# A change to a kernel

A Trainium2 kernel in raw Bass. Each change is traced through the code before it is run; then its result is given, and at the end why.

## The inputs

From the reference program:

~~~python
kernel_name = 'mk_seq_postln_d1_jaxref_r4_6d01df'
~~~

The reference program's inputs, by name, type and shape:

~~~text
L0_attn_x: float32 [16, 512, 256]
L0_attn_Wq: float32 [256, 256]
L0_attn_bq: float32 [256]
L0_attn_Wk: float32 [256, 256]
L0_attn_bk: float32 [256]
L0_attn_Wv: float32 [256, 256]
L0_attn_bv: float32 [256]
L0_attn_Wo: float32 [256, 256]
L0_attn_bo: float32 [256]
L0_ffn_wqkv: float32 [2, 256, 1536]
L0_ffn_q_scale: float32 [2, 64]
L0_ffn_k_scale: float32 [2, 64]
L0_ffn_wo: float32 [2, 512, 256]
L0_ffn_ln_g: float32 [2, 256]
L0_ffn_ln_b: float32 [2, 256]
L0_ffn_w1: float32 [2, 256, 1364]
L0_ffn_b1: float32 [2, 1364]
L0_ffn_w2: float32 [2, 682, 256]
L0_ffn_b2: float32 [2, 256]
~~~

## The kernel

This version passes the check below. Parts that the changes do not touch are left out, as marked.

~~~python
from contextlib import ExitStack
import numpy as np
import concourse.bass as bass
from concourse import mybir
F32 = mybir.dt.float32
F32R = mybir.dt.float32r
BF16 = mybir.dt.bfloat16
ACT = mybir.ActivationFunctionType
ALU = mybir.AluOpType
AX = mybir.AxisListType
P = 128
SEQS, SEQ, CH = 16, 512, 256
TILES = SEQ // P
CT = CH // P
HEADS, HDIM = 16, 16
JH = HEADS // CT
UNITS = TILES * TILES
EPS = 1e-5
TERMS = [(0, 0), (0, 1), (1, 0), (1, 1), (0, 2), (2, 0), (1, 2), (2, 1)]
def need(engine, sem, value):
    if not (isinstance(value, int) and value <= 0):
        engine.wait_ge(sem, value)
def lagged(n, u, lag, steps):
    return (n, 0, u - lag) if u >= lag else (n - 1, 1, u - lag + steps)
def exists(n):
    return not isinstance(n, int) or 0 <= n < SEQS
def less_at_of(ready_at, u):
# ... lines 28 to 34 stand in the diff
        return ctx.enter_context(nc.semaphore("a_" + name))
    def bank(name, shape=(P, 512)):
        return ctx.enter_context(nc.psum_tensor("a_" + name, list(shape), F32))
    wq, wk, wv, wo = (sb(n, [P, CT, CH]) for n in ("wq", "wk", "wv", "wo"))
    bq, bk = (sb(n, [P, CT]) for n in ("bq", "bk"))
    bv_rows, bo_row = sb("bv", [P, CH]), sb("bo", [1, CH])
    bo_terms, bo_rest, bo_rows = sb("bo_t", [1, 3, CH], BF16), sb("bo_r", [1, 2, CH]), sb("bo_b", [3, CH], BF16)
    ones_b = sb("ones_b", [3, P], BF16)
    x_tok = sb("x", [P, TILES, CH])
    x_res = [sb(f"xr{i}", [P, CH]) for i in range(2)]
    xT = sb("xT", [P, CT, SEQ])
    parts = [sb(f"parts{i}", [P, 3, CT, SEQ], BF16) for i in range(2)]
    qk8 = [[sb(f"{n}8{i}", [P, JH, CT, SEQ], BF16) for n in "qk"] for i in range(2)]
    v_pad = [sb(f"v{i}", [P, TILES, HEADS // 2, 64]) for i in range(2)]
    NE = 4
    probs = [sb(f"p{i}", [P, HEADS, P]) for i in range(NE)]
# ... lines 51 to 67 stand in the diff
    s_x = sem("x_loaded")
    s_xr = [sem(f"x_rows_loaded{i}") for i in range(2)]
    s_bo = sem("bias_terms")
    s_bor = sem("bias_rows")
    s_pz = sem("vpad_zeroed")
    s_pt = sem("proj_psum")
    s_xT = sem("xT_evacuated")
    s_part = sem("part")
    s_less = sem("less_part")
# ... lines 77 to 89 stand in the diff
    s_oT = sem("oT")
    s_Y = sem("Y")
    s_r = sem("resid")
    s_st = sem("stats_done")
    s_rs = sem("rstd")
    s_sh = sem("mean_shift")
    s_n = sem("normed")
    s_out = [sem(f"stored{i}") for i in range(2)]
    PACKED = 16 * 2 * len(TERMS)
    T_AT, V_AT, V_OUT_AT = 0, (12, 13, 14, 14), (14, 15)
# ... lines 100 to 106 stand in the diff
    block = ctx.enter_context(nc.Block())
    def sequences(engine, one):
        one(0, 0, 0)
        with engine.Fori(0, (SEQS - 4) // 2) as i:
            one(2 * i + 1, 1, i)
            one(2 * i + 2, 0, i + 1)
        for n in range(SEQS - 3, SEQS + 1):
            one(n, n % 2, n // 2)
    def part_count(n, i, part):
        return PARTS * 4 * n + ORDER.index((i, part)) + 1
    def less_count(n, i, part):
        return 8 * n + LESS.index((i, part)) + 1
    def parts_at(u):
        first = [(i, part) for i in range(4) if u == READY_AT[i] + 1 for part in range(2)]
        last = [(i, 2) for i in range(4) if u == READY_AT[i] + 2]
        return first[:1] + last + first[1:]
    def part_count_order():
        order = [(i, part) for u in range(UNITS) for i, part in parts_at(u)]
        return order
    ORDER = part_count_order()
    LESS = [(i, part) for u in range(UNITS) for i, part in less_at_of(READY_AT, u)]
    def units_of(n):
        return range(UNITS if exists(n) else LAST_LAG + 1)
    @block.sync
    def _(sp):
        def load_x(n):
            sp.dma_start(x_tok[:], x_in[bass.ts(n, 1), :, :].rearrange("a (t p) c -> p (a t) c", p=P)
                         ).then_inc(s_x, 16)
        def load_rows(n, qt):
            need(sp, s_r, TILES * n + qt - 1)
            sp.dma_start(x_res[qt % 2][:], x_in[bass.ts(n, 1), qt * P:(qt + 1) * P, :].rearrange("a p c -> p (a c)")
                         ).then_inc(s_xr[qt % 2], 16)
# ... lines 139 to 162 left out
        def one(n, par, r):
            for u in units_of(n):
                if u == X_AT and exists(n) and exists(n + 2):
                    sp.wait_ge(s_pt, 8 * (n + 1) + CT)
                    load_x(n + 2)
                if u % TILES == TILES - 1 and exists(n):
                    load_rows(n, u // TILES)
                if u in PACK_AT and exists(n) and exists(n + 1):
                    pack(n + 1, 1 - par, PACK_AT.index(u))
                nn, back, uu = lagged(n, u, 9, UNITS)
                if uu % TILES == TILES - 1 and exists(nn):
# ... lines 174 to 178 left out
        for i in range(2):
            sp.wait_ge(s_out[i], 16 * SEQS * TILES // 2)
# ... lines 181 to 183 left out
    def _(pool):
        def sum_heads(n, u):
            U = UNITS * n + u
            e = probs[u % NE]
            need(pool, s_zt, 2 * U)
            pool.wait_ge(s_exp, 4 * U + 4)
            nc.gpsimd.tensor_tensor(z8[:], e[:, 0:8], e[:, 8:16], ALU.add).then_inc(s_zt, 1)
            pool.wait_ge(s_zt, 2 * U + 1)
            need(pool, s_z, U - 3)
            nc.gpsimd.tensor_tensor(z4[u % 4][:], z8[:, 0:4], z8[:, 4:8], ALU.add).then_inc(s_zt, 1)
        def normalise(n, u):
            e = probs[u % NE][:, DVE_HEADS:]
            pool.wait_ge(s_zi, UNITS * n + u + 1)
            nc.gpsimd.tensor_tensor(e, e, zinv[u % 2][:].unsqueeze(1).to_broadcast([P, HEADS - DVE_HEADS, P]),
                                    ALU.mult).then_inc(s_pp, 1)
        def rstd_of(n, qt):
            m = TILES * n + qt
            pool.wait_ge(s_st, 3 * m + 3)
            need(pool, s_n, m - 1)
            nc.gpsimd.tensor_tensor(rstd[qt % 2][:], vareps[qt % 2][:], half[:, 0:1], ALU.pow).then_inc(s_rs, 1)
        nc.gpsimd.memset(ones_b[:], 1.0).then_inc(s_pz, 1)
        for i in range(2):
            nc.gpsimd.memset(v_pad[i][:], 0.0).then_inc(s_pz, 1)
        def one(n, par, r):
            for u in units_of(n):
                nn, back, uu = lagged(n, u, 3, UNITS)
                if exists(nn):
                    normalise(nn, uu)
                if exists(n):
                    sum_heads(n, u)
                nn, back, uu = lagged(n, u, 7, UNITS)
                if uu % TILES == TILES - 1 and exists(nn):
                    rstd_of(nn, uu // TILES)
        sequences(pool, one)
    @block.scalar
    def _(act):
        def evacuate_xT(n):
            for ct in range(CT):
                act.wait_ge(s_pt, 8 * n + ct + 1)
                nc.scalar.activation(xT[:, ct], B[ct][:], ACT.Copy).then_inc(s_xT, 1)
        def part_of_qk(n, i, part):
            which, ot = divmod(i, CT)
            if part == 0:
                act.wait_ge(s_pt, 8 * n + 3 + i)
            else:
# ... lines 229 to 234 stand in the diff
            part_of_qk(0, i, part)
        def normalise_rows(nn, qt):
            m = TILES * nn + qt
            act.wait_ge(s_sh, m + 1)
            need(act, s_out[qt % 2], 16 * (2 * nn + qt // 2))
            nc.scalar.activation(normed[qt % 2][:], resid[qt % 2][:], ACT.Identity, bias=shift[qt % 2][:, 0:1],
                                 scale=rstd[qt % 2][:, 0:1]).then_inc(s_n, 1)
        def one(n, par, r):
            for u in units_of(n):
                if exists(n):
                    U = UNITS * n + u
                    need(act, s_av, U - NE + 1)
                    for b in range(4):
# ... lines 248 to 253 stand in the diff
                for i, part in parts_now[:-1]:
                    part_of_qk(n + 1, i, part)
                nn, back, uu = lagged(n, u, 3, UNITS)
                if uu % TILES == TILES - 1 and exists(nn):
                    qt = uu // TILES
                    act.wait_ge(s_av, UNITS * nn + uu + 1)
                    need(act, s_Y, TILES * nn + qt - 1)
                    nc.scalar.activation(oT[qt % 2][:], O[:, 0:CT], ACT.Copy).then_inc(s_oT, 1)
                for i, part in parts_now[-1:]:
                    part_of_qk(n + 1, i, part)
                nn, back, uu = lagged(n, u, 9, UNITS)
                if uu % TILES == TILES - 1 and exists(nn):
                    normalise_rows(nn, uu // TILES)
        sequences(act, one)
    @block.vector
    def _(dve):
        def evacuate_v(n, par, j):
            need(dve, s_av, UNITS * (n - 1))
            dve.wait_ge(s_pt, 8 * n + 7 + j)
            src = B[j][:].rearrange("p (t h e d) -> p t h e d", t=2, e=2, d=HDIM)
            bias = bv_rows[:].rearrange("p (h e d) -> p h e d", e=2, d=HDIM)
            for e in range(2):
                last = nc.vector.tensor_tensor(
                    v_pad[par][:, 2 * j:2 * j + 2, :, 48 * e:48 * e + HDIM], src[:, :, :, e],
                    bias[:, :, e].unsqueeze(1).to_broadcast([P, 2, HEADS // 2, HDIM]), ALU.add)
            last.then_inc(s_vv, 1)
        dve.wait_ge(s_w, 16 * 8)
        rest = [bo_row[0:1], bo_rest[0:1, 0], bo_rest[0:1, 1]]
        for t in range(3):
            if t:
                dve.wait_ge(s_bo, 2 * t - 1)
                nc.vector.tensor_tensor(rest[t], rest[t - 1], bo_terms[0:1, t - 1], ALU.subtract).then_inc(s_bo, 1)
                dve.wait_ge(s_bo, 2 * t)
            nc.vector.tensor_copy(bo_terms[0:1, t], rest[t]).then_inc(s_bo, 1)
        dve.wait_ge(s_pz, 3)
        evacuate_v(0, 0, 0)
        evacuate_v(0, 0, 1)
        def one(n, par, r):
# ... lines 292 to 314 stand in the diff
                    dve.wait_ge(s_xr[qt % 2], 16 * (2 * nr + qt // 2 + 1))
                    need(dve, s_n, TILES * nr + qt - 1)
                    nc.vector.tensor_tensor(resid[qt % 2][:], Y, x_res[qt % 2][:], ALU.add).then_inc(s_r, 1)
# ... lines 318 to 324 stand in the diff
                nn, back, uu = lagged(n, u, 8, UNITS)
                if uu % TILES == TILES - 1 and exists(nn):
                    qt = uu // TILES
                    m = TILES * nn + qt
                    dve.wait_ge(s_rs, m + 1)
                    need(dve, s_n, m - 1)
                    nc.vector.tensor_scalar(shift[qt % 2][:], mv[qt % 2][:, 0:1], rstd[qt % 2][:, 0:1], -1.0,
                                            ALU.mult, ALU.mult).then_inc(s_sh, 1)
                nn, back, uu = lagged(n, u, 7, UNITS)
                if uu % TILES == TILES - 1 and exists(nn):
                    qt = uu // TILES
                    m = TILES * nn + qt
                    dve.wait_ge(s_st, 3 * m + 1)
                    nc.vector.memset(carrier[:], 0.0)
                    nc.vector.bn_aggr(mv[qt % 2][:], stats[:]).then_inc(s_st, 1)
                    dve.wait_ge(s_st, 3 * m + 2)
                    nc.vector.tensor_scalar(vareps[qt % 2][:], mv[qt % 2][:, 1:2], EPS, None, ALU.add).then_inc(s_st, 1)
                nn, back, uu = lagged(n, u, 6, UNITS)
                if uu % TILES == TILES - 1 and exists(nn):
                    m = TILES * nn + uu // TILES
                    dve.wait_ge(s_r, m + 1)
                    nc.vector.bn_stats(stats[:], resid[uu // TILES % 2][:]).then_inc(s_st, 1)
                if u in V_OUT_AT and exists(n) and exists(n + 1):
                    evacuate_v(n + 1, 1 - par, V_OUT_AT.index(u))
        sequences(dve, one)
    @block.tensor
    def _(pe):
        def piece_free(n, piece):
            if piece < 2:
                need(pe, s_vv, 2 * n - 1 + piece)
            elif piece < 4:
                pe.wait_ge(s_xT, 2 * n + piece - 1)
            else:
                pe.wait_ge(s_part, part_count(n, piece - 4, PARTS - 1))
        def transpose_x(n):
            for ct in range(CT):
                piece_free(n, ct)
                for t in range(TILES):
                    last = nc.tensor.transpose(B[ct][:, t * P:(t + 1) * P], x_tok[:, t, ct * P:(ct + 1) * P], ident[:])
# ... lines 364 to 373 left out
                last.then_inc(s_pt, 1)
        def less_part(n, i, part):
            which, ot = divmod(i, CT)
            pe.wait_ge(s_part, part_count(n, i, part))
            nc.tensor.matmul(B[ot][:], minus_identb[:], parts[which][:, part, ot], start=False, stop=True,
                             skip_group_check=True).then_inc(s_less, 1)
        def project_v(n, tile, k):
            j, t = divmod(tile, 2)
            if t == 0 and k == 0:
                piece_free(n, 6 + j)
            last = nc.tensor.matmul(B[j][:, t * CH:(t + 1) * CH], xT[:, k, tile * P:(tile + 1) * P], wv[:, k],
                                    start=(k == 0), stop=(k == CT - 1), skip_group_check=True)
            if t == 1 and k == CT - 1:
                last.then_inc(s_pt, 1)
        def output(n, uu):
            qt = uu // TILES
            m = TILES * n + qt
            pe.wait_ge(s_oT, m + 1)
            nc.tensor.matmul(Y, ones_b[:], bo_rows[:], start=True, stop=False, skip_group_check=True)
            for k in range(CT):
                last = nc.tensor.matmul(Y, oT[qt % 2][:, k], wo[:, k], start=False, stop=(k == CT - 1),
                                        skip_group_check=True)
            last.then_inc(s_Y, 1)
        def scores_bank(n, par, r, u, b):
            U = UNITS * n + u
            if u == 0 and b == 0:
                for of in s_pack[par]:
                    pe.wait_ge(of, PACKED * (r + 1))
            qt, kt = u // TILES, u % TILES
            q8, k8 = qk8[par]
            need(pe, s_exp, 4 * U - 3 + b)
            for h in range(4 * b, 4 * b + 4):
# ... lines 406 to 412 stand in the diff
            for b in range(4):
                nc.tensor.matmul(S[:, 4 * b:4 * b + 4], identr[:],
                                 negmax[u % 2][:].unsqueeze(1).to_broadcast([P, 4, P]),
                                 start=False, stop=True, skip_group_check=True).then_inc(s_sub, 1)
        def times_v(nn, uu, pn, part):
            qt, kt = uu // TILES, uu % TILES
            t, e = divmod(part, 2)
            if part == 0:
                if kt == 0:
                    need(pe, s_oT, TILES * nn + qt)
                pe.wait_ge(s_p, UNITS * nn + uu + 1)
                if uu == 0:
                    pe.wait_ge(s_vv, 2 * nn + 2)
            if part == 2 * (DVE_HEADS // JH):
                pe.wait_ge(s_pp, UNITS * nn + uu + 1)
            for g in range(4):
                last = nc.tensor.matmul(
                    O[32 * g:32 * g + 32, t], v_pad[pn][:, kt, 4 * t + g, 32 * e:32 * e + 32],
                    probs[uu % NE][:, JH * t + 2 * g + e], start=(kt == 0 and t == 0 and e == 0),
                    stop=(kt == TILES - 1 and e == 1 and t == 1), tile_position=(0, 32 * g),
                    skip_group_check=True)
            if part == 3:
                last.then_inc(s_av, 1)
        def sum_z(nn, uu):
            U = UNITS * nn + uu
# ... lines 438 to 444 stand in the diff
        pe.wait_ge(s_x, 16)
        transpose_x(0)
        for i in range(4):
            for k in range(CT):
                project_qk(0, i, k)
            for part in range(PARTS - 1):
                less_part(0, i, part)
        for tile in range(TILES):
            for k in range(CT):
                project_v(0, tile, k)
        pe.wait_ge(s_bor, 16 * 3)
        for b in range(4):
            scores_bank(0, 0, 0, 0, b)
        def one(n, par, r):
            for u in units_of(n):
                ahead = exists(n) and exists(n + 1)
                if exists(n):
                    less_max(UNITS * n + u, u)
                nn, _, uu = lagged(n, u, 2, UNITS)
                if exists(nn):
                    nr, _, ur = lagged(n, u, 5, UNITS)
                    if ur % TILES == TILES - 1 and exists(nr):
                        pe.wait_ge(s_r, TILES * nr + ur // TILES + 1)
                    sum_z(nn, uu)
                for b in range(4):
                    if exists(n) and u < UNITS - 1:
                        scores_bank(n, par, r, u + 1, b)
                    elif ahead:
                        scores_bank(n + 1, 1 - par, r + par, 0, b)
                lesses = less_at_of(READY_AT, u) if ahead else []
                for i, part in lesses:
                    if part == 1:
                        less_part(n + 1, i, part)
                nn, back, uu = lagged(n, u, 3, UNITS)
                if exists(nn):
                    for part in range(4):
                        times_v(nn, uu, par if not back else 1 - par, part)
                for i, part in lesses:
                    if part == 0:
                        less_part(n + 1, i, part)
                nn, _, uu = lagged(n, u, 4, UNITS)
                if uu % TILES == TILES - 1 and exists(nn):
                    output(nn, uu)
                if ahead:
                    if u == T_AT:
                        pe.wait_ge(s_x, 16 * (n + 2))
                        transpose_x(n + 1)
                    for i in range(4):
                        for k in range(CT):
                            if QK_AT[i][k] == u:
                                project_qk(n + 1, i, k)
                    for tile in range(TILES):
                        for k in range(CT):
                            if V_AT[tile] == u:
                                project_v(n + 1, tile, k)
        sequences(pe, one)
def make_constants(nc, ctx):
    def sb(name, shape, dtype=F32):
# ... lines 503 to 525 stand in the diff
LHEADS, LDIM = 8, 64
INNER = LHEADS * LDIM
HID = int(CH * 4 * 2 / 3)
CHUNKS = -(-HID // P)
HC = -(-HID // CHUNKS)
LAST = HID - (CHUNKS - 1) * HC
ALL_SEQS = LAYERS * SEQS
ALL_TILES = ALL_SEQS * TILES
MASKED = -1e30
PAIRS = INNER // P
IH = INNER // P
def layer_of(n):
    return n // SEQS
def load_layer(nc, ctx, tag):
    def sb(name, shape, dtype=F32):
        return ctx.enter_context(nc.sbuf_tensor(f"w{tag}_" + name, shape, dtype))
    return {"o": sb("o", [P, IH, CH]), "w2": sb("w2", [P, CHUNKS, CH]),
            "b1": sb("b1", [P, 2, CHUNKS]), "ln_g": sb("g", [P, CT]), "ln_b": sb("b", [P, CT])}
LAYER_LOADS = 7
SPLITS = [("wqkv", 0), ("w1", 0), ("wqkv", 1), ("w1", 1)]
def load_raw(engine, stage, w, j, sem):
    name, layer = SPLITS[j]
    src = w[name][layer].rearrange("(k p) o -> p k o", p=P)
    engine.dma_start(stage[:, :, 0:src.shape[-1]], src).then_inc(sem, 16)
def start_layer_loads(engine, dst, w, layer, sem):
    full = (CHUNKS - 1) * HC
    def load(out, src):
        engine.dma_start(out, src).then_inc(sem, 16)
    load(dst["o"][:], w["wo2"][layer].rearrange("(k p) o -> p k o", p=P))
    load(dst["w2"][0:HC, 0:CHUNKS - 1], w["w2"][layer, 0:full].rearrange("(k p) o -> p k o", p=HC))
    load(dst["w2"][0:LAST, CHUNKS - 1], w["w2"][layer, full:HID])
    load(dst["w2"][LAST:LAST + 1, CHUNKS - 1], w["b2"][layer:layer + 1])
    load(dst["b1"][0:HC], w["b1"][layer])
    for name in ("ln_g", "ln_b"):
        load(dst[name][:], w[name][layer])
def layers(nc, ctx, x_a, x_b, y_out, w, W, raw, consts):
    ident, half, identb = consts["ident"], consts["minus_half"], consts["identb"]
    def sb(name, shape, dtype=F32):
        return ctx.enter_context(nc.sbuf_tensor("b_" + name, shape, dtype))
    def sem(name):
        return ctx.enter_context(nc.semaphore("b_" + name))
    def bank(name, shape=(P, 512)):
        return ctx.enter_context(nc.psum_tensor("b_" + name, list(shape), F32))
# ... lines 569 to 611 left out
    X = [bank(f"X{i}") for i in range(3)]
    SB = bank("S", (P, 4, 2 * P))
    M = bank("M")
    F = [bank(f"F{i}", (P, 2, 2 * P)) for i in range(2)]
# ... lines 616 to 638 left out
    s_S = sem("scores")
# ... lines 640 to 672 left out
    def split_at(n, w_):
        return {(0, 2): 1, (SEQS - 1, 2): 2, (SEQS, 3): 3}.get((n, w_)) if isinstance(n, int) else None
# ... lines 675 to 679 left out
    def gated(engine, unit, n, w_, t):
        h, _, m = output_half(n, w_)
# ... lines 682 to 686 left out
        unit.tensor_tensor(a_sb[h][0:HC, 0:CHUNKS - 1, cols], a_sb[h][0:HC, 0:CHUNKS - 1, cols],
                           g_sb[h][0:HC, 0:CHUNKS - 1, cols], ALU.mult)
        unit.tensor_tensor(a_sb[h][0:LAST, CHUNKS - 1, cols], a_sb[h][0:LAST, CHUNKS - 1, cols],
                           g_sb[h][0:LAST, CHUNKS - 1, cols], ALU.mult).then_inc(s_um[t], 1)
# ... lines 691 to 694 left out
    def sequences(engine, one):
        def peeled(n):
            one(n, n % 2, n // 2, lambda d: (n + d) // SEQS)
        for n in range(4):
            peeled(n)
        for layer, first, end in ((0, 4, SEQS - 2), (1, SEQS + 2, 2 * SEQS - 2)):
# ... lines 701 to 705 left out
    def back(n, w, lag):
        return (n, w - lag) if w >= lag else (n - 1, w - lag + TILES)
    @block.sync
    def _(sp):
        def load_x(n, par, r, layer):
            src = x_a if layer == 0 else x_b
            s = n - layer * SEQS
# ... lines 713 to 724 left out
        def one(n, par, r, layer):
            for w_ in range(TILES):
                T = TILES * n + w_
                j = {(0, 0): 1, (0, 3): 2, (SEQS - 1, 3): 3}.get((n, w_)) if isinstance(n, int) else None
# ... lines 729 to 731 left out
                n1, w1 = back(n, w_, 1)
# ... lines 733 to 740 left out
                if w_ % 2 == 0:
                    h, d, m = finished_half(n, w_)
                    if seq_exists(m):
                        if layer(-d) == LAYERS - 1:
                            sp.wait_ge(s_y, 2 * (m - SEQS) + h + 1)
                            dst, src, s = y_out, y[h], m - SEQS
# ... lines 747 to 751 left out
                if w_ == (2 if isinstance(n, int) and n == SEQS + 1 else 1) and seq_exists(n + 1) and seq_exists(n):
                    need(sp, s_x2, TILES * n)
                    if isinstance(n, int) and SEQS <= n + 1 <= SEQS + 2:
                        for h in range(2):
                            sp.wait_ge(s_stored[h], 16 * (n - SEQS + 2 if n + 1 < SEQS + 2 else SEQS))
                    load_x(n + 1, 1 - par, None, layer(1))
                if w_ % 2 == 1:
                    h, d, m = output_half(n, w_)
                    if seq_exists(m) and layer(-d) == LAYERS - 1:
                        sp.wait_ge(s_stored[h], 16 * m)
                        sp.dma_start(x0[h][:], x_a[bass.ts(m - SEQS, 1), h * 2 * P:(h + 1) * 2 * P, :]
# ... lines 763 to 769 left out
    def _(pool):
        def rotate(t):
            pool.wait_ge(s_rot, 2 * t + 1)
            nc.gpsimd.tensor_tensor(t1[0][:], t1[0][:], t2[0][:], ALU.add).then_inc(s_qr, 1)
            pool.wait_ge(s_rot, 2 * t + 2)
            nc.gpsimd.tensor_tensor(t1[1][:], t1[1][:], t2[1][:], ALU.add).then_inc(s_ks, 1)
        def norms(t, p):
            pool.wait_ge(s_ss, 2 * t + 2)
            need(pool, s_pr, 2 * t - 2)
            nc.gpsimd.tensor_tensor(rn[p][:], ssc[:], half[:], ALU.pow).then_inc(s_rn, 1)
# ... lines 780 to 793 left out
        def one(n, par, r, layer):
            for w_ in range(TILES):
# ... lines 796 to 806 left out
                if w_ % 2 == 0:
                    h, d, m = finished_half(n, w_)
                    if seq_exists(m) and layer(-d) == LAYERS - 1:
                        j = 2 * (m - SEQS) + h
                        pool.wait_ge(s_fs, 6 * j + 6)
                        nc.gpsimd.tensor_tensor(frstd[:, :, 0], fve[:, :, 0], half[:, 0:2], ALU.pow).then_inc(s_fr, 1)
                if tile_exists(T - 1):
                    p = (w_ + 1) % 2
                    pool.wait_ge(s_st, 4 * (T - 1) + 4)
                    need(pool, s_hn, T - 2)
                    nc.gpsimd.tensor_tensor(rstd[p][:, 0:1], ve[p][:, 0:1], half[:, 0:1], ALU.pow).then_inc(s_rs, 1)
# ... lines 818 to 823 left out
    def _(act):
        def evacuate_hT(T, n, w_, layer):
            act.wait_ge(s_hT, T + 2)
            if tile_exists(T + 1):
                p = (w_ + 1) % 2
                nc.scalar.activation(hT0[p][:, HIGH], X[2][:, 0:P], ACT.Copy)
                nc.scalar.activation(hT1[p][:, HIGH, 1:P + 1], X[2][:, P:2 * P], ACT.Copy)
                last_col = zero_col[:] if (w_ + 1) % TILES == TILES - 1 else X[2][:, 2 * P - 1:2 * P]
                last = nc.scalar.activation(hT1[1 - p][:, HIGH, 0:1], last_col, ACT.Copy)
            if tile_exists(T - 2):
                n2, w2_ = back(n, w_, 2)
                W2 = W[layer(0 if w_ >= 2 else -1)]
                need(act, s_hnl, T - 2)
                for ct in range(CT):
                    for dst in (hnT[:, HIGH, ct, w2_ * P:(w2_ + 1) * P], hnT32[:, ct]):
                        last = nc.scalar.activation(dst, X[2][:, (2 + ct) * P:(3 + ct) * P], ACT.Identity,
                                                    bias=W2["ln_b"][:, ct:ct + 1], scale=W2["ln_g"][:, ct:ct + 1])
            last.then_inc(s_hTe, 1)
        def layernorm(t, p, w2_, par2):
            act.wait_ge(s_lsh, t + 1)
            need(act, s_hT, t + 3)
            for dst, src in ((hn[:, 0:P], x2[par2][:, w2_, 0:P]), (hn[:, P:CH], hs[:, w2_])):
                last = nc.scalar.activation(dst, src, ACT.Identity, bias=shift[p][:, 0:1], scale=rstd[p][:, 0:1])
            last.then_inc(s_hn, 1)
        def squares(t):
            act.wait_ge(s_q, t + 1)
            need(act, s_ss, 2 * t - 1)
            nc.scalar.activation(sq[:, 0], X[0][:], ACT.Square).then_inc(s_sq, 1)
            act.wait_ge(s_k, t + 1)
            nc.scalar.activation(sq[:, 1], X[1][:], ACT.Square).then_inc(s_sq, 1)
        def evacuate_v(t, w_):
            act.wait_ge(s_v, t + 1)
            need(act, s_AV, t - 2)
            nc.scalar.activation(v[:, w_], X[2][:], ACT.Copy).then_inc(s_ve, 1)
# ... lines 858 to 863 left out
        def split_high(j):
            need(act, s_raw, 16 * j)
            if j == 2:
                act.wait_ge(s_v, TILES * SEQS)
            if j == 3:
                act.wait_ge(s_F, 3 * TILES * SEQS)
            src, high, _ = split_weights(j)
# ... lines 871 to 877 left out
        def one(n, par, r, layer):
            for w_ in range(TILES):
# ... lines 880 to 884 left out
                if live:
                    act.wait_ge(s_qkT, 2 * T + 1)
                    nc.scalar.activation(qT[:, HIGH], X[0][:].rearrange("p (b q) -> p b q", q=P), ACT.Copy).then_inc(s_qkTe, 1)
                    act.wait_ge(s_qkT, 2 * T + 2)
                    nc.scalar.activation(kT[:, HIGH, :, p], X[1][:].rearrange("p (b q) -> p b q", q=P), ACT.Copy
# ... lines 890 to 929 left out
        def exps(T, w_, hf):
            act.wait_ge(s_nb, 2 * T + hf + 1)
            for e in range(2):
                for ps in range(2):
                    i, h = 2 * e + ps, 4 * hf + 2 * ps + e
                    last = nc.scalar.activation(probs[hf][:, i, keys(w_)], SB[:, i, keys(w_)], ACT.Exp,
                                                bias=nb[hf][:, i:i + 1], scale=rn[w_ % 2][:, h:h + 1],
# ... lines 937 to 942 left out
    def _(dve):
        def rot_products(t, w_, layer):
            for i in range(2):
                dve.wait_ge(s_sq, 2 * t + i + 1)
                need(dve, s_qkT, 2 * t - 1 + i)
                src = X[i][:].rearrange("p (h d) -> p h d", d=LDIM)
# ... lines 949 to 952 left out
                nc.vector.tensor_tensor(t1[i][:], src, cos, ALU.mult)
                nc.vector.tensor_tensor(t2[i][:, :, 0:H], src[:, :, H:LDIM], sin[:, :, 0:H], ALU.mult)
                nc.vector.tensor_tensor(t2[i][:, :, H:LDIM], src[:, :, 0:H], sin[:, :, H:LDIM], ALU.mult
                                        ).then_inc(s_rot, 1)
            nc.vector.tensor_reduce(out=ss[:].rearrange("p (a h) -> p a h", a=2), in_=sq[:], axis=AX.X, op=ALU.add
                                    ).then_inc(s_ss, 1)
            dve.wait_ge(s_ss, 2 * t + 1)
            need(dve, s_rn, t)
            nc.vector.tensor_scalar(ssc[:], ss[:], 1e-24, None, ALU.max).then_inc(s_ss, 1)
        def scale_k(t, p):
            dve.wait_ge(s_rn, t + 1)
            nc.vector.tensor_tensor(t1[1][:], t1[1][:], rn[p][:, LHEADS:2 * LHEADS].unsqueeze(2)
                                    .to_broadcast([P, LHEADS, LDIM]), ALU.mult).then_inc(s_kr, 1)
        def low_qkT(T, i, p):
            dst, high = ((qT[:, LOW], qT[:, HIGH]), (kT[:, LOW, :, p], kT[:, HIGH, :, p]))[i]
            dve.wait_ge(s_qkTe, 2 * T + i + 1)
            nc.vector.tensor_tensor(dst, X[i][:].rearrange("p (b q) -> p b q", q=P), high, ALU.subtract
                                    ).then_inc(s_qkTl, 1)
        def row_max(T, w_, hf):
            cols = slice(0, P) if w_ == 0 else slice(0, 2 * P)
            dve.wait_ge(s_S, 2 * T + hf + 1)
            nc.vector.tensor_reduce(out=mx[:], in_=SB[:, :, cols], axis=AX.X, op=ALU.max).then_inc(s_mx, 1)
            dve.wait_ge(s_mx, 2 * T + hf + 1)
            nc.vector.scalar_tensor_tensor(
                out=nb[hf][:].rearrange("p (e s) -> p e s", e=2), in0=mx[:].rearrange("p (e s) -> p e s", e=2),
                scalar=-1.0, in1=rn[w_ % 2][:, 4 * hf:4 * hf + 4].rearrange("p (s e) -> p e s", e=2),
                op0=ALU.mult, op1=ALU.mult).then_inc(s_nb, 1)
        def value(T, i, w_, layer):
# ... lines 981 to 983 left out
            nc.vector.tensor_scalar(a_sb[w_ // 2][0:rows, c], F[i % 2][0:rows, 0],
                                    W[layer(-1)]["b1"][0:rows, 0, c:c + 1], None, ALU.add).then_inc(s_Fa, 1)
# ... lines 986 to 989 left out
        def low_hT(T, w_):
            p = (w_ + 1) % 2
            dve.wait_ge(s_hTe, T + 2)
            nc.vector.tensor_tensor(hT0[p][:, LOW], X[2][:, 0:P], hT0[p][:, HIGH], ALU.subtract)
            nc.vector.tensor_tensor(hT1[p][:, LOW, 1:P + 1], X[2][:, P:2 * P], hT1[p][:, HIGH, 1:P + 1], ALU.subtract)
            last_col = zero_col[:] if (w_ + 1) % TILES == TILES - 1 else X[2][:, 2 * P - 1:2 * P]
# ... lines 996 to 1001 left out
        for layer in range(LAYERS):
            need(dve, s_tab, TILES * layer)
            for t in range(TILES):
                nc.vector.tensor_tensor(tab[layer][:, t], base_tab[:, t], srow[layer][:], ALU.mult).then_inc(s_tab, 1)
# ... lines 1006 to 1008 left out
        def one(n, par, r, layer):
            for w_ in range(TILES):
# ... lines 1011 to 1013 left out
                if tile_exists(T - 2):
                    dve.wait_ge(s_rs, T - 1)
                    need(dve, s_hn, T - 3)
                    nc.vector.tensor_scalar(shift[p][:, 0:1], mv[p][:, 0:1], rstd[p][:, 0:1], -1.0,
                                            ALU.mult, ALU.mult).then_inc(s_lsh, 1)
# ... lines 1019 to 1024 left out
                if tile_exists(T - 1):
                    dve.wait_ge(s_AV, T)
                    nc.vector.reciprocal(rinv[:], rs[1 - p][:]).then_inc(s_ri, 1)
                    dve.wait_ge(s_ri, T)
                    nc.vector.tensor_tensor(o_n[:].rearrange("p (h d) -> p h d", d=LDIM),
                                            M[:].rearrange("p (h d) -> p h d", d=LDIM),
                                            rinv[:].unsqueeze(2).to_broadcast([P, LHEADS, LDIM]), ALU.mult
# ... lines 1032 to 1036 left out
                if tile_exists(T - 1):
                    n1, w1_ = back(n, w_, 1)
                    p1 = par if w_ >= 1 else 1 - par
                    dve.wait_ge(s_wo, T)
                    nc.vector.tensor_tensor(x2[p1][:, w1_], M[:, 0:CH], x_tok[p1][:, w1_], ALU.add).then_inc(s_x2, 1)
# ... lines 1042 to 1057 left out
                if tile_exists(T - 1):
# ... lines 1059 to 1069 left out
                    nc.vector.tensor_scalar(ve[q][:, 0:1], mv[q][:, 1:2], EPS, None, ALU.add).then_inc(s_st, 1)
                h, d, m = output_half(n, w_)
                if seq_exists(m):
# ... lines 1073 to 1076 left out
                    nc.vector.tensor_tensor(xo[h][:, t], F[1][:, t], x2[pm][:, 2 * h + t], ALU.add).then_inc(s_xo, 1)
# ... lines 1078 to 1084 left out
        def final_stats(m, h):
            j = 2 * (m - SEQS) + h
            dve.wait_ge(s_xo, 4 * m + 2 * h + 2)
            dve.wait_ge(s_x0[h], 16 * (m - SEQS + 1))
            nc.vector.tensor_tensor(xo[h][:], xo[h][:], x0[h][:], ALU.add).then_inc(s_fs, 1)
# ... lines 1090 to 1097 left out
            nc.vector.tensor_scalar(fve[:, :, 0], fmv[:, :, 1], EPS, None, ALU.add).then_inc(s_fs, 1)
        def final_norm(m, h):
            j = 2 * (m - SEQS) + h
            dve.wait_ge(s_fr, j + 1)
            for t in range(2):
                last = nc.vector.tensor_scalar(y[h][:, t], xo[h][:, t], fmv[:, t, 0:1], frstd[:, t, 0:1],
                                               ALU.subtract, ALU.mult)
# ... lines 1105 to 1107 left out
    def _(pe):
# ... lines 1109 to 1111 left out
        def transpose_h(T, n, w_, par):
            need(pe, s_ve, min(T + 1, ALL_TILES) if isinstance(T, int) else T + 1)
            if not (isinstance(T, int) and T < 0):
                pe.wait_ge(s_hTe, T + 1)
            if tile_exists(T + 1):
# ... lines 1117 to 1120 left out
                for ct in range(CT):
                    last = nc.tensor.transpose(X[2][:, ct * P:(ct + 1) * P], x_tok[pn][:, wn, ct * P:(ct + 1) * P], ident[:])
            if tile_exists(T - 2):
                pe.wait_ge(s_hn, T - 1)
                for ct in range(CT):
                    last = nc.tensor.transpose(X[2][:, (2 + ct) * P:(3 + ct) * P], hn[:, ct * P:(ct + 1) * P], ident[:])
# ... lines 1127 to 1130 left out
        def projection_ready(t, layer):
            pe.wait_ge(s_hTl, t + 1)
            if isinstance(t, int) and t % (TILES * SEQS) == 0:
                pe.wait_ge(s_split, SPLITS.index(("wqkv", layer)) + 1)
            need(pe, s_qkTl, 2 * t)
        def project(i, signal):
            for k in range(CT):
                for a, b in PART_PAIRS:
                    last = nc.tensor.matmul(X[i][:], hT_of(k, a), wqkv[:, b, k, i * INNER:(i + 1) * INNER],
# ... lines 1140 to 1146 left out
        def scores(T, w_, hf):
            need(pe, s_PTe, 2 * T + hf)
# ... lines 1149 to 1163 left out
            last.then_inc(s_S, 1)
        def transpose_probs(T, w_, hf):
            pe.wait_ge(s_pr, 2 * T + hf + 1)
            for i in range(4):
                for a in range(1 if w_ == 0 else 2):
                    last = nc.tensor.transpose(SB[:, i, a * P:(a + 1) * P], probs[hf][:, i, a * P:(a + 1) * P], ident[:])
# ... lines 1170 to 1183 left out
        def hidden(T, i, w_, layer):
            f = 3 * (T - TILES) + i
            c, hf = 3 * (w_ % 2) + i, w_ // 2
            if i == 0:
                if w_ % 2 == 0:
                    pe.wait_ge(s_hnl, T - 2)
                if isinstance(T, int) and T % (TILES * SEQS) == TILES:
                    pe.wait_ge(s_split, SPLITS.index(("w1", layer(-1))) + 1)
                need(pe, s_Fa, f)
            elif i == 1:
                need(pe, s_Fa, f - 2)
                need(pe, s_xo, T - 6)
# ... lines 1196 to 1215 left out
        def one(n, par, r, layer):
            for w_ in range(TILES):
# ... lines 1218 to 1221 left out
                if live:
                    pe.wait_ge(s_qr, T + 1)
                    for b in range(PAIRS):
                        last = nc.tensor.transpose(X[0][:, b * P:(b + 1) * P], t1[0][:, 2 * b:2 * b + 2].rearrange("p h d -> p (h d)"), ident[:])
                    last.then_inc(s_qkT, 1)
                    pe.wait_ge(s_kr, T + 1)
                    for b in range(PAIRS):
                        last = nc.tensor.transpose(X[1][:, b * P:(b + 1) * P], t1[1][:, 2 * b:2 * b + 2].rearrange("p h d -> p (h d)"), ident[:])
# ... lines 1230 to 1234 left out
                if tile_exists(T - 1):
                    n1, w1_ = back(n, w_, 1)
# ... lines 1237 to 1239 left out
                if tile_exists(T - 1):
                    pe.wait_ge(s_on, T)
                    for b in range(IH):
                        last = nc.tensor.transpose(M[:, b * P:(b + 1) * P], o_n[:, b * P:(b + 1) * P], ident[:])
# ... lines 1244 to 1259 left out
                if live:
                    scores(T, w_, 1)
                    need(pe, s_x2, T)
# ... lines 1263 to 1286 left out
def rotary_tables():
# ... lines 1288 to 1291 left out
    scale = base[None, :] ** ((t - np.float32(SEQ // 2)) / np.float32(64.0))[:, None]
    cos, sin = np.cos(freqs), np.sin(freqs)
    both = lambda a, b: np.concatenate([a, b], axis=1)
    q = [np.float32(8.0) * both(cos * scale, cos * scale), np.float32(8.0) * both(-sin * scale, sin * scale)]
    k = [both(cos / scale, cos / scale), both(-sin / scale, sin / scale)]
    return np.stack(q + k, axis=1).astype(np.float32)
def build(nc, w, y_out):
    x_a = nc.dram_tensor("x_after_heads", (SEQS, SEQ, CH), F32).ap()
    x_b = nc.dram_tensor("x_after_layer", (SEQS, SEQ, CH), F32).ap()
    with ExitStack() as ctx:
        consts = make_constants(nc, ctx)
        W0 = load_layer(nc, ctx, 0)
        raw = ctx.enter_context(nc.sbuf_tensor("raw_weights", [P, CT, 3 * INNER], F32))
        with ExitStack() as stage:
            head_attention(nc, stage, w["x"], w, x_a, consts, W0, raw)
        with ExitStack() as stage:
            W1 = load_layer(nc, stage, 1)
            layers(nc, stage, x_a, x_b, y_out, w, [W0, W1], raw, consts)
def kernel(**inputs):
# ... lines 1311 to 1315 left out
    def on_partitions(a, size=P):
        a = np.concatenate([a, np.zeros(a.shape[:-1] + (-a.shape[-1] % size,), a.dtype)], axis=-1)
        return np.moveaxis(a.reshape(a.shape[:-1] + (-1, size)), -1, 1)
    def swapped(a):
        return np.concatenate([a[..., LDIM // 2:], a[..., :LDIM // 2]], axis=-1)
# ... lines 1321 to 1336 left out
    out = nc.dram_tensor("out_0", (SEQS, SEQ, CH), F32, kind="ExternalOutput").ap()
# ... lines 1338 to 1340 left out
~~~

## The check

Each version is built for the chip and then run in the instruction-level simulator with its race detector on. The run must end, and the outputs must be finite and agree with the reference within bounds. A version can fail by a data race, a semaphore race, a deadlock, NaN or inf, wrong values, a read of memory that it has not written, or a refusal by the build. The simulator fills memory that was never written with NaN and refuses most reads of bytes that still belong to an earlier tile.

## Change 1, to the kernel above

~~~diff
--- before.py
+++ after.py
@@ -28,7 +28,7 @@
     return [(i, 1) for i in range(4) if u == ready_at[i] + 2] + [(i, 0) for i in range(4) if u == ready_at[i] + 1]
 def head_attention(nc, ctx, x_in, w, x_out, consts, W0=None, raw=None):
     ident, identr, half = consts["ident"], consts["identr"], consts["minus_half"]
-    ones_row, minus_identb = consts["ones_row"], consts["minus_identb"]
+    minus_ident, minus_identb = consts["minus_ident"], consts["minus_identb"]
     def sb(name, shape, dtype=F32):
         return ctx.enter_context(nc.sbuf_tensor("a_" + name, shape, dtype))
     def sem(name):
@@ -51,17 +51,19 @@
     z8, z4 = sb("z8", [P, 8, P]), [sb(f"z4{i}", [P, 4, P]) for i in range(4)]
     zinv = [sb(f"zi{i}", [P, P]) for i in range(2)]
     negmax = [sb(f"nm{i}", [P, P], F32R) for i in range(2)]
+    half_max = [sb(f"hm{i}", [P, P]) for i in range(2)]
+    ln_z, guess = sb("ln_z", [P, P]), [sb(f"zg{i}", [P, P]) for i in range(2)]
     oT = [sb(f"oT{i}", [P, CT, P]) for i in range(2)]
     resid = [sb(f"r{i}", [P, CH]) for i in range(2)]
     stats, carrier, mv = sb("stats", [P, 6]), sb("carrier", [P, 1]), [sb(f"mv{i}", [P, 2]) for i in range(2)]
     vareps, rstd, shift = ([sb(f"{n}{i}", [P, 1]) for i in range(2)] for n in ("ve", "rs", "sh"))
     normed = [sb(f"n{i}", [P, CH]) for i in range(2)]
     S = bank("S", (P, HEADS, P))
-    O = bank("O", (P, CT + 1, P))
-    ZI = O[:, CT]
+    O = bank("O", (P, CT + 2, P))
+    ZI, ZR = O[:, CT], O[:, CT + 1]
     YZ = bank("YZ", (P, 2, CH))
     Y = YZ[:, 0]
-    Z = YZ[:, 1, :P]
+    MZ = YZ[:, 1, :P]
     B = [bank("B0"), bank("B1")]
     s_w = sem("weights_loaded")
     s_w0 = sem("next_weights_loaded")
@@ -77,13 +79,17 @@
     s_vv = sem("v_evacuated")
     s_pack = [[sem(f"packed_{n}{i}") for n in "qk"] for i in range(2)]
     s_S = sem("scores")
+    s_hm = sem("half_max")
     s_nm = sem("negmax")
     s_sub = sem("scores_less_max")
     s_exp = sem("exp")
     s_zt = sem("z_tree")
     s_z = sem("z")
-    s_zr = sem("z_reciprocal")
+    s_lz = sem("ln_z")
+    s_zg = sem("zinv_guessed")
+    s_zr = sem("z_times_guess")
     s_zi = sem("zinv")
+    s_zp = sem("zinv_in_psum")
     s_p = sem("probs")
     s_pp = sem("probs_by_pool")
     s_av = sem("av")
@@ -100,7 +106,7 @@
     QK_AT = ((1, 2), (4, 5), (6, 8), (9, 10))
     READY_AT = tuple(at[1] for at in QK_AT)
     PARTS = 3
-    DVE_HEADS = 11
+    DVE_HEADS = 12
     PACK_AT = tuple(u + 2 for u in READY_AT)
     X_AT = 2
     LAST_LAG = 9
@@ -229,6 +235,15 @@
                 act.wait_ge(s_less, less_count(n, i, part - 1))
             nc.scalar.activation(parts[which][:, part, ot], B[ot][:], ACT.Identity,
                                  bias=(bq, bk)[which][:, ot:ot + 1]).then_inc(s_part, 1)
+        def guess_zinv(n, u):
+            U = UNITS * n + u
+            act.wait_ge(s_z, U + 1)
+            need(act, s_zg, U)
+            nc.scalar.activation(ln_z[:], MZ, ACT.Ln, scale=-1.0).then_inc(s_lz, 1)
+            act.wait_ge(s_lz, U + 1)
+            need(act, s_zp, U - 1)
+            nc.scalar.activation(guess[u % 2][:], ln_z[:], ACT.Exp, scale=-1.0).then_inc(s_zg, 1)
+        nc.scalar.preload_act_table_set("natural_log_exp_and_others")
         act.wait_ge(s_w, 16 * 8)
         evacuate_xT(0)
         for i, part in ORDER:
@@ -248,6 +263,9 @@
                         hs = slice(4 * b, 4 * b + 4)
                         act.wait_ge(s_sub, 4 * U + b + 1)
                         nc.scalar.activation(probs[u % NE][:, hs], S[:, hs], ACT.Exp, scale=HDIM ** -0.5).then_inc(s_exp, 1)
+                nn, back, uu = lagged(n, u, 2, UNITS)
+                if exists(nn):
+                    guess_zinv(nn, uu)
                 parts_now = parts_at(u) if exists(n) and exists(n + 1) else []
                 if exists(n) and exists(n + 1) and u == T_AT + 1:
                     evacuate_xT(n + 1)
@@ -292,23 +310,29 @@
             for u in units_of(n):
                 if exists(n):
                     U = UNITS * n + u
-                    dve.wait_ge(s_S, U + 1)
+                    for i in range(2):
+                        dve.wait_ge(s_S, 2 * U + i + 1)
+                        need(dve, s_nm, U)
+                        nc.vector.tensor_reduce(
+                            out=half_max[i][:], in_=S[:, 8 * i:8 * i + 8].rearrange("p h q -> p q h"),
+                            axis=AX.X, op=ALU.max, negate=True).then_inc(s_hm, 1)
+                    dve.wait_ge(s_hm, 2 * U + 2)
                     need(dve, s_sub, 4 * U - 4)
-                    nc.vector.tensor_reduce(out=negmax[u % 2][:], in_=S[:].rearrange("p h q -> p q h"),
-                                            axis=AX.X, op=ALU.max, negate=True).then_inc(s_nm, 1)
+                    nc.vector.tensor_tensor(negmax[u % 2][:], half_max[0][:], half_max[1][:], ALU.min
+                                            ).then_inc(s_nm, 1)
                 nn, back, uu = lagged(n, u, 3, UNITS)
                 nr, _, ur = lagged(n, u, 5, UNITS)
                 residual_now = ur % TILES == TILES - 1 and exists(nr)
                 if exists(nn):
                     U = UNITS * nn + uu
-                    dve.wait_ge(s_z, U + 1)
+                    dve.wait_ge(s_zg, U + 1)
                     if residual_now:
                         dve.wait_ge(s_Y, TILES * nr + ur // TILES + 1)
                     need(dve, s_av, U)
                     no, _, uo = lagged(n, u, 4, UNITS)
                     if uo % TILES == TILES - 1 and exists(no):
                         dve.wait_ge(s_oT, TILES * no + uo // TILES + 1)
-                    nc.vector.reciprocal(ZI, Z).then_inc(s_zr, 1)
+                    nc.vector.tensor_tensor(ZR, MZ, guess[uu % 2][:], ALU.mult).then_inc(s_zr, 1)
                 if residual_now:
                     qt = ur // TILES
                     dve.wait_ge(s_Y, TILES * nr + qt + 1)
@@ -318,7 +342,10 @@
                 if exists(nn):
                     dve.wait_ge(s_zr, U + 1)
                     need(dve, s_pp, U - 1)
-                    nc.vector.tensor_copy(zinv[uu % 2][:], ZI).then_inc(s_zi, 1)
+                    for out, done in ((zinv[uu % 2][:], s_zi), (ZI, s_zp)):
+                        nc.vector.scalar_tensor_tensor(out=out, in0=ZR, scalar=2.0, in1=guess[uu % 2][:],
+                                                       op0=ALU.add, op1=ALU.mult).then_inc(done, 1)
+                    dve.wait_ge(s_zp, U + 1)
                     e = probs[uu % NE][:, :DVE_HEADS]
                     nc.vector.tensor_tensor(e, e, ZI.unsqueeze(1).to_broadcast([P, DVE_HEADS, P]),
                                             ALU.mult).then_inc(s_p, 1)
@@ -406,7 +433,7 @@
                 last = nc.tensor.matmul(S[:, h], k8[:, h % JH, h // JH, kt * P:(kt + 1) * P],
                                         q8[:, h % JH, h // JH, qt * P:(qt + 1) * P],
                                         start=(h % 4 == 0), stop=(h % 4 == 3))
-            if b == 3:
+            if b % 2 == 1:
                 last.then_inc(s_S, 1)
         def less_max(U, u):
             pe.wait_ge(s_nm, U + 1)
@@ -438,7 +465,7 @@
             need(pe, s_zr, U)
             pe.wait_ge(s_zt, 2 * U + 2)
             for j in range(4):
-                last = nc.tensor.matmul(Z, ident[:], z4[uu % 4][:, j], start=(j == 0), stop=(j == 3),
+                last = nc.tensor.matmul(MZ, minus_ident[:], z4[uu % 4][:, j], start=(j == 0), stop=(j == 3),
                                         skip_group_check=True)
             last.then_inc(s_z, 1)
         pe.wait_ge(s_w, 16 * 8)
@@ -503,23 +530,24 @@
         return ctx.enter_context(nc.sbuf_tensor("c_" + name, shape, dtype))
     c = {"ident": sb("ident", [P, P]), "identr": sb("identr", [P, P], F32R),
          "identb": sb("identb", [P, P], BF16), "minus_identb": sb("minus_identb", [P, P], BF16),
-         "minus_half": sb("half", [P, 16]), "ones_row": sb("ones", [1, P])}
+         "minus_ident": sb("minus_ident", [P, P]),
+         "minus_half": sb("half", [P, 16])}
     s_i = ctx.enter_context(nc.semaphore("c_identity"))
     with nc.Block() as block:
         @block.gpsimd
         def _(pool):
             nc.gpsimd.memset(c["minus_half"][:], -0.5).then_inc(s_i, 1)
-            nc.gpsimd.memset(c["ones_row"][:], 1.0).then_inc(s_i, 1)
             nc.gpsimd.memset(c["ident"][:], 0.0).then_inc(s_i, 1)
-            pool.wait_ge(s_i, 3)
+            pool.wait_ge(s_i, 2)
             nc.gpsimd.affine_select(out=c["ident"][:], in_=c["ident"][:], compare_op=ALU.not_equal, fill=1.0, base=0,
                                     pattern=[[-1, P]], channel_multiplier=1).then_inc(s_i, 1)
         @block.vector
         def _(dve):
-            dve.wait_ge(s_i, 4)
+            dve.wait_ge(s_i, 3)
             nc.vector.tensor_copy(c["identr"][:], c["ident"][:]).then_inc(s_i, 1)
             nc.vector.tensor_copy(c["identb"][:], c["ident"][:]).then_inc(s_i, 1)
             nc.vector.tensor_scalar(c["minus_identb"][:], c["ident"][:], -1.0, None, ALU.mult).then_inc(s_i, 1)
+            nc.vector.tensor_scalar(c["minus_ident"][:], c["ident"][:], -1.0, None, ALU.mult).then_inc(s_i, 1)
             dve.wait_ge(s_i, 7)
     return c
 LAYERS = 2
~~~

### Trace

1. Hunks in order.
- Head: `ones_row` unbound, `minus_ident` bound.
- Buffers: SBUF `half_max` x2, `ln_z`, `guess` x2. `O` grows to (P, 4, P); `ZI`, `ZR` are its columns 2 and 3; `MZ` replaces `Z` in `YZ`.
- Semaphores: `s_hm`, `s_lz`, `s_zg`, `s_zp` are new; `s_zr` has a new meaning.
- `DVE_HEADS` goes 11 to 12.
- ACT: `guess_zinv` (Ln, Exp) at lag 2 and a table preload.
- DVE: two half reductions and a min; the reciprocal becomes a multiply and two `scalar_tensor_tensor`.
- PE: `s_S` increments at b = 1 and 3; `sum_z` uses `minus_ident`.
- Constants: `ones_row` removed, `minus_ident` added, `s_i` counts changed.

2. Constants. Pool increments `s_i` to 2 with two memsets, waits 2, and `affine_select` makes 3. DVE waits 3, adds four and waits 7. `minus_ident` is written inside that block, before `sum_z` reads it. Printed code has no further read of `ones_row`; some lines are left out.

3. PSUM size. `O` is 4 x 128 x 4 = 2048 bytes, exactly one bank. `YZ` is 2 x 256 x 4 = 2048 bytes, also one bank. So Y and MZ share a bank, and O, ZI and ZR share another. SBUF grows by about 2.5 KiB per partition; the total is not formed here.

4. Scores and max. For unit U, PE makes `s_S` 2U+1 after banks 0 and 1, and 2U+2 after banks 2 and 3. DVE reads `S[:, 0:8]` (banks 0, 1) after the first and `S[:, 8:16]` after the second. PE writing banks 2 and 3 meanwhile touches other banks. U=0: waits 1, 2, then `s_hm` 2. U=1: waits 3, 4, with `need(dve, s_nm, 1)` protecting `half_max`. U=255: waits 511, 512. Negated maxima combined by `ALU.min` give minus the overall max. `negmax[u % 2]` reuse keeps `need(dve, s_sub, 4 * U - 4)`. Closed.

5. Arithmetic. MZ = -Z. Ln with scale -1 gives ln Z; Exp with scale -1 gives g near 1/Z. ZR = -Z g, and (ZR + 2) g is one Newton step. Z lies between 1 and 16 after the max subtraction, so Ln is finite. The Trainium skill, in its ScalarE page, puts exp and ln in `natural_log_exp_and_others`, and says cheap functions such as copy and identity are in every set. Each DVE instruction has one PSUM tensor input: MZ with SBUF guess, ZR with SBUF guess, ZI with SBUF probs. Values hold.

6. Slots. Exp into `guess[u % 2]` needs `s_zp` >= U-1, so unit U-2's two readers are done. `ln_z` is rewritten after `s_zg` >= U. `zinv` keeps `need(dve, s_pp, U - 1)`. DVE waits `s_zr` U+1 before reading ZR and `s_zp` U+1 before reading ZI. The next MZ write waits `s_zr` >= U, which follows `s_zg` and so the Ln read. Bytes are ordered.

7. `DVE_HEADS = 12`: 12 // 8 = 1, so the `s_pp` wait stays at part 2, before heads 8 to 15. Pool takes four heads, 12 to 15. Closed.

8. Deadlock question. Number iterations G = 16n + u. ACT at G needs `s_z` of G-2, made by PE at G; that needs ZR of G-3 from DVE at G; that needs `s_zg` of G-3 from ACT at G-1. DVE at G needs Y from PE at G-1 and `s_av` from PE at G-1. PE's `sum_z` sits before the scores of G+1, which need exps of G, and ACT issues these before the guess. No cycle. In the tail n=16, u=0 and 1 guess units 14 and 15 of n=15, matching `sum_z`.

9. Bank O. DVE touches ZR and ZI after `need(dve, s_av, U)`, and PE's `times_v` of U waits `s_p` U+1. The ACT copy of O is covered by DVE's `s_oT` wait. Both new products lie inside that window. Closed.

10. Bank YZ. ACT is a new reader: `nc.scalar.activation(ln_z[:], MZ, ACT.Ln, scale=-1.0)`. Can PE write Y meanwhile? Take row end W (W % 4 = 3). PE at iteration W+4 issues `sum_z(W+2)`, scores of W+5, `times_v(W+1)`, then `output(W)` into Y. ACT at iteration W+4 issues exps of W+4, then Ln for W+2 after `s_z` >= W+3. Both follow `sum_z(W+2)`, so a direct order must be found.

11. Does PE wait for that Ln before `output(W)`? Take W=3, iteration 7. Its waits are `s_nm` 8; `s_zr` 5 (unit 4); `s_zt` 12 (Pool's sums of unit 5); `s_exp` up to 32, exps of unit 7 issued before the Ln; `s_p` 5 and `s_pp` 5 (unit 4, using guess 4 from ACT iteration 6); and `s_oT` 1, from ACT iteration 6. `less_part(1, 1, 1)` waits on a part that ACT makes in iteration 6. None follows Ln of unit 5.

12. Does ACT wait for the output? Ln of unit 5 has `act.wait_ge(s_z, 6)` and `need(act, s_zg, 5)`. Neither includes `s_Y` 1. So PE's write of `YZ[:, 0]` and ACT's read of `YZ[:, 1, :P]` are unordered both ways.

13. Other row ends. At u=3 and u=11 with a next sequence, READY_AT + 1 gives 3 and 11, and `less_part` part 0 before the output waits for `part_of_qk`, issued after the Ln; those happen to be ordered. At u=7 and u=15, and in the last sequence at 3, 7, 11, 15, nothing orders them.

14. Does disjointness of columns help? The Trainium skill's PSUM page says a TensorE write and a ScalarE read in one bank and quadrant at once collide even at disjoint columns, and advises guarding by bank. The DVE reader carries that guard: `if residual_now: dve.wait_ge(s_Y, ...)` before reading MZ. The DVE read of unit W+1 precedes `output(W)` through `s_p`. The new ACT read at lag 2 runs an iteration earlier than the guarded DVE read and has no counterpart wait.

15. DVE reading Y against ACT Ln of W+3: `sum_z(W+3)` waits `s_r` and Ln follows it, so ordered.

16. Weighing. Arithmetic, slots, counts and progress close. The one fault is ACT's Ln against PE's bias and output matmuls in bank YZ, first at unit 7 of sequence 0. In time the Ln likely finishes during `times_v`, so a detector that looks only at actual overlap could miss it; one that asks for ordering reports it. The forecast is a data race by bank conflict.

Verdict before the run: it fails with a data race (chance of passing: 32 in 100).

### Result

The version failed with a data race.

~~~text
PsumBankConflict: PSUM bank conflict (core 0): PE WRITE(a_YZ) and the earlier Activation READ(a_YZ) both use PSUM bank 5, partitions 0-31, and nothing orders them: the earlier instruction is Activation instruction #65 and engine PE is only synchronized with Activation instructions through #64.
Prior Instruction I-1947 : ACT Activation wait:S[a_zinv_guessed]>=5 out=[dt.float32@a_ln_z_set:[[128, 128], [1, 128]]] in=[dt.float32@a_YZ_set+256:[[512, 128], [1, 128]], 0, -1, 0] func=ActivationFunctionType.Ln  update:S[a_ln_z]++1
Current Instruction I-7166 :  PE Matmult wait:S[a_oT]>=1 out=[dt.float32@a_YZ_set:[[512, 128], [1, 256]]] in=[dt.bfloat16@a_bo_b_set:[[256, 3], [1, 256]], dt.bfloat16@a_ones_b_set:[[128, 3], [1, 128]]] start_tensor_calc=True stop_tensor_calc=False tile_size=(32, 128) tile_position=(0, 0) 
~~~

## Trying a fix

Steps 11 to 13 found this. The PE write of `a_YZ` (I-7166, `s_oT` >= 1) is the bias matmul of `output(0, 3)`. Activation #65 (I-1947, `s_zg` >= 5) is the Ln of unit 5, one past #64. The repair makes `output` wait on `s_lz` for unit W+2, capped at 256.

~~~diff
--- before.py
+++ after.py
@@ -417,4 +417,6 @@
             m = TILES * n + qt
             pe.wait_ge(s_oT, m + 1)
+            lnz_done = UNITS * n + uu + 3
+            pe.wait_ge(s_lz, min(lnz_done, UNITS * SEQS) if isinstance(n, int) else lnz_done)
             nc.tensor.matmul(Y, ones_b[:], bo_rows[:], start=True, stop=False, skip_group_check=True)
             for k in range(CT):
~~~

For W=3 the wait is `s_lz` 6, the Ln of unit 5; for W=255 the cap gives 256 instead of 258. The Ln needs `s_z` W+3, which PE signals before `output`, so no cycle appears. The next Ln follows `sum_z(W+3)`, issued after `output`. The DVE read of Y is then ordered after the Ln too. What remains is the risk of a fault hidden behind the first, in left-out lines, space or accuracy. Chance of passing: 88 in 100.

The patched version passed the check.

The run confirms that the `s_lz` wait orders PE's write after the Ln; the patched version was not run on a chip. It cures the fault and gives up overlap between `output(W)` and the Ln of unit W+2. At the row ends that step 13 found ordered, the wait is redundant. No run tested the cap of 256 alone. A wait of ACT on `s_Y` of W before the Ln of unit W+2 would not do with the present instruction order. At `u` = 3 (from sequence 1 on) and `u` = 11, with a next sequence, PE's `less_part` of part 0 stands before `output` and waits for a part that ACT issues after the Ln, so the two engines would wait for each other.

## Why change 1 failed

The rule is in the Trainium skill's PSUM page: two engines on one bank and quadrant must be ordered, even at disjoint columns. Before the change ACT did not read this bank: DVE read Z, guarded by `dve.wait_ge(s_Y, ...)` on one side and by `s_p` on the other. If the accesses overlap, a chip raises `PSUM_COLLISION` and may read wrong data.

The trace in hindsight. The forecast was right. Step 11 decided it by finding no wait of PE that follows the Ln of unit 5; step 12 closed the other direction.

One count is off: step 6 speaks of two readers of `guess`, but three DVE instructions read it, the multiply into ZR and the two `scalar_tensor_tensor`. `s_zp` is on the last of them, so the conclusion there stands.

Step 16's timing remark, that the Ln "likely finishes during `times_v`", is a guess. The result settles its doubt about the detector: missing order is reported as such. Step 2 left `ones_row` readers to lines left out, and step 3 did not form the SBUF total; the patched version built and passed. The failing version's message names one row end only; the wait in the patched version covers each place in step 13.

To carry over. When a change makes another engine access a PSUM bank, check that waits, in one direction or the other, order that access against every access by a different engine to the same bank and 32-partition quadrant, reads included and whatever the columns. A guard held by the old reader on its own engine does not by itself cover the new one.
